# A change to a kernel

A Trainium2 kernel in raw Bass. Each change is traced through the code before it is run; then its result is given, and at the end why.

## The kernel

This version passes the check below. Parts that the changes do not touch are left out, as marked.

~~~python
from contextlib import ExitStack
import concourse.bass as bass
from concourse import mybir
F32 = mybir.dt.float32
ALU = mybir.AluOpType
ACT = mybir.ActivationFunctionType
AX = mybir.AxisListType
P = 128
EPS = 1e-5
LAG = 3
def steps(pairs, groups, chunks):
    last = groups - 1
    out = [("xT", 0), ("xT", 1), ("bind",), ("self_scores", 0), ("xT", 2), ("self_scores", 1), ("self_out", 0),
           ("xT", 3), ("self_scores", 2), ("self_out", 1), ("norm1", 0), ("self_scores", 3), ("ctxT", 0, 0, 0),
           ("self_out", 2), ("norm1", 1), ("x1T", 0), ("ctxT", 0, 0, 1), ("self_out", 3), ("norm1", 2),
           ("x1T", 1), ("wqT", 0), ("wqT", 1), ("norm1", 3), ("x1T", 2), ("wqT", 2), ("wqT", 3), ("columns",),
           ("ctxT", 0, 1, 0), ("x1T", 3), ("ctxT", 0, 1, 1)]
    out += [("q", m) for m in range(4)]
    for m in range(4):
        out += [("g", m), ("c", m)]
    for j in range(pairs):
        out += [("scores", j, 0), ("ctxT", j, last, 0)]
        if j > 0:
            out.append(("norm2", j - 1))
        out.append(("ctxT", j, last, 1))
        out += [("scores", j, g) for g in range(1, groups)]
        out.append(("bias", j))
        if j > 0:
            out.append(("x2T", j - 1))
        if j + 1 < pairs:
            halves = [("ctxT", j + 1, g, h) for g in range(last) for h in range(2)]
        else:
            halves = [("ffn", (0, 1), c) for c in range(chunks)]
            out.append(("proj", (0, 1)))
        for g in range(groups):
            out += [halves.pop(0), ("exp", j, g)]
        out += halves
        if j + 1 == pairs:
            out += [("ffn_sum", (0, 1)), ("pT", j), ("ffn_out", (0, 1)), ("proj", (2,)), ("norm3", 0), ("norm3", 1)]
        else:
            out.append(("pT", j))
        out.append(("attend", j))
    out += [("ffn", (2,), c) for c in range(5)] + [("norm2", 3), ("ffn", (2,), 5), ("x2T", 3)]
    out += [("ffn", (2,), c) for c in range(6, chunks)] + [("ffn_sum", (2,)), ("proj", (3,))]
    out += [("ffn", (3,), 0), ("ffn", (3,), 1), ("ffn_out", (2,))] + [("ffn", (3,), c) for c in range(2, 6)]
    out += [("norm3", 2)] + [("ffn", (3,), c) for c in range(6, chunks)]
    out += [("ffn_sum", (3,)), ("ffn_out", (3,)), ("norm3", 3)]
    return out
def decoder_layer(nc, x, ctx, bv_q, bv_k, bv_v, Wq, bq, Wk, bk, U1, V1, U2, V2, b1, b2, out):
    B, T, D = x.shape
    S = ctx.shape[1]
    H, HD = bv_q.shape
    R = U1.shape[1]
    INTER = U2.shape[0]
    PAIRS = B // 2
    TP = P // 2
    KD = D // P
    KT = 12
    Q = S // KT
    GROUPS = 3
    KG = KT // GROUPS
    GC = KG * Q
    FC = -(-INTER // P)
    FT = INTER - (FC - 1) * P
    RING = 5
    SLOTS = 4
    SELF_SCALE = 4.0 * float(HD) ** -0.5
    X_SCALE = float(D) ** -0.5
    QA = 112
    assert D == 512 and HD == P and H == KD and R == P and Q * KT == S and Q <= P and GC <= 512
    assert PAIRS == 4 and T <= TP
    STEPS = steps(PAIRS, GROUPS, FC)
    es = ExitStack()
    with es:
        def sb(name, shape):
            return es.enter_context(nc.sbuf_tensor(name, shape, F32))
        def ps(name, shape):
            return es.enter_context(nc.psum_tensor(name, shape, F32))
        def sem(name):
            return es.enter_context(nc.semaphore(name))
        ctx_sb = sb("ctx_sb", [P, SLOTS, KT, D])
        ctxT = sb("ctxT", [P, 2, 2, KD, GC])
        prob = sb("prob", [P, KT, Q])
        probT = sb("probT", [P, KT, P])
        X = sb("X", [P, PAIRS, D])
        gT = sb("gT", [P, KD, B, TP])
        u2 = sb("u2", [P, FC, R])
        b2_rows = sb("b2_rows", [P, D])
        shared = sb("shared", [P, 8192 + KD * B * T])
        wkv = shared[:, 0:2048].rearrange("p (k x) -> p k x", k=KD)
        wqT = shared[:, 2048:4096].rearrange("p (k x) -> p k x", k=KD)
        qT = shared[:, 4096:6144].rearrange("p (k b t) -> p k b t", k=KD, b=B)
        x1T = shared[:, 6144:6144 + KD * B * T].rearrange("p (k b t) -> p k b t", k=KD, b=B)
        NMAX = 4 * T
        v1 = shared[:, 0:2 * INTER]
        at = 2 * INTER
        x2T = shared[:, at:at + KD * B * T].rearrange("p (k n) -> p k n", k=KD)
        at += KD * B * T
        prT = shared[:, at:at + NMAX]
        at += NMAX
        act = shared[:, at:at + FC * NMAX].rearrange("p (c n) -> p c n", c=FC)
        at += FC * NMAX
        gate = shared[:, at:at + 2 * NMAX].rearrange("p (a n) -> p a n", a=2)
        at += 2 * NMAX
        tanh = shared[:, at:at + 2 * NMAX].rearrange("p (a n) -> p a n", a=2)
        at += 2 * NMAX
        u1 = shared[:, at:at + KD * R].rearrange("p (k r) -> p k r", k=KD)
        at += KD * R
        v2 = shared[:, at:at + D]
        at += D
        assert at <= 8192 + KD * B * T
        zT = sb("zT", [P, 2, 2, TP])
        early = ctx_sb[:, SLOTS - 1].rearrange("p k x -> p (k x)")
        wq = early[:, 0:2048].rearrange("p (k x) -> p k x", k=KD)
        xT = early[:, 2048:3072].rearrange("p (a h t) -> p a h t", a=2, h=H)
        kqT = early[:, 3072:4096].rearrange("p (a h t) -> p a h t", a=2, h=H)
        selfp = early[:, 4096:5120].rearrange("p (a h t) -> p a h t", a=2, h=H)
        val = early[:, 5120:6144].rearrange("p (a n) -> p a n", a=2)
        ident = sb("ident", [P, P])
        mask = sb("mask", [P, P])
        NROW = 2 * KD + 2 * FC
# ... lines 122 to 146 left out
        psS = ps("psS", [P, GROUPS, 512])
# ... lines 148 to 153 left out
        ctx_in = [[sem(f"ctx_in{s}_{g}") for g in range(GROUPS)] for s in range(SLOTS)]
# ... lines 155 to 164 left out
        val_ready = sem("val_ready")
        tanh_ready = sem("tanh_ready")
        selfp_ready = sem("selfp_ready")
        var_ready = sem("var_ready")
        rstd_ready = sem("rstd_ready")
        x1_ready = sem("x1_ready")
        x2_ready = sem("x2_ready")
        x2b_ready = sem("x2b_ready")
        q_ready, c_ready, g_ready = sem("q_ready"), sem("c_ready"), sem("g_ready")
        scored = sem("scored")
        bias_ready = sem("bias_ready")
        exp_ready = sem("exp_ready")
        attended = sem("attended")
        turn_full = [sem("turn_full_act"), sem("turn_full_dve")]
        turned = [sem("turned_act"), sem("turned_dve")]
        worked = sem("worked")
        v_bound = sem("v_bound")
        summed = sem("summed")
        self_added = sem("self_added")
# ... lines 184 to 191 left out
        FFN_COUNT = {g: i for i, g in enumerate(((0, 1), (2,), (3,)))}
        turn_of, work_of = {}, {}
# ... lines 194 to 197 left out
        for s in STEPS:
# ... lines 199 to 210 left out
            if read is not None:
# ... lines 212 to 222 left out
                for d in done:
                    work_bank.append(len(job_read) % RING)
                    job_read.append((read, d))
        def turn(n):
            return ring[:, turn_bank[n]]
        def work(n):
            return ring[:, work_bank[n]]
        def wait_turned(eng, first, count=1):
            for e in range(2):
                counts = [c for by, c in turn_by[first:first + count] if by == e]
                if counts:
                    eng.wait_ge(turned[e], counts[-1])
        def wait_turn_full(eng, n):
            e, count = turn_by[n]
            eng.wait_ge(turn_full[e], count)
        def turned_into(step, i):
            n = turn_of[step] + i
# ... lines 240 to 245 left out
                return wqT[:, :, m * P:(m + 1) * P], bank.rearrange("p (k t) -> p k t", k=KD)
            if kind in ("x1T", "x2T"):
                src = bank.rearrange("p (k b t) -> p k b t", k=KD, b=2)[:, :, :, 0:T]
                p = step[1]
                if kind == "x1T":
                    return x1T[:, :, 2 * p:2 * p + 2, :], src
                return x2T[:, :, 2 * T * p:2 * T * (p + 1)].rearrange("p k (b t) -> p k b t", b=2), src
            if kind == "ctxT":
                _, j, g, h = step
                return ctxT[:, (GROUPS * j + g) % 2, h, i, :], bank[:, 0:GC]
            return probT[0:Q, KG * i:KG * i + KG, :], bank[0:Q].rearrange("p (k t) -> p k t", k=KG)
        def columns(group):
            return len(group) * 2 * T
        def wait_x(eng, p):
            if p < 2:
                eng.wait_ge(x_in[0], 32)
            else:
                eng.wait_ge(x_in[1], 32)
            if p == 3:
                eng.wait_ge(x_in[2], 32)
        def piece(c):
            return P if c < FC - 1 else FT
        block = es.enter_context(nc.Block())
        @block.sync
        def _(sp):
            def load_x(h, p0, count, rows_):
                src = bass.AP(tensor=x.tensor, offset=(2 * p0 + h) * T * D,
                              ap=[[D, rows_], [2 * T * D, count], [1, D]])
                sp.dma_start(X[h * TP:h * TP + rows_, p0:p0 + count, :], src).then_inc(x_in[p0 // 2 + p0 // 3], 16)
            load_x(0, 0, 2, TP)
            load_x(1, 0, 2, TP)
            load_x(0, 2, 2, TP)
            load_x(1, 2, 1, TP)
            load_x(1, 3, 1, T)
            sp.dma_start(X[TP + T:P, PAIRS - 1, :], x[0, 0:TP - T, :]).then_inc(x_in[2], 16)
            def load_ctx(b, g):
                slot = b % SLOTS
                if b >= SLOTS:
                    sp.wait_ge(attended, GROUPS * (b // 2 - SLOTS // 2) + g + 1)
                v = ctx[b].rearrange("(q k) x -> q k x", k=KT)
                ks = slice(KG * g, KG * g + KG)
                for q0, q1 in ((0, QA), (QA, Q)):
                    sp.dma_start(ctx_sb[q0:q1, slot, ks, :], v[q0:q1, ks, :]).then_inc(ctx_in[slot][g], 16)
            for g in range(GROUPS):
                for b in range(2):
                    load_ctx(b, g)
                if g == 0:
                    sp.dma_start(wq, Wq.rearrange("(k p) x -> p k x", p=P)).then_inc(wq_in, 16)
                    sp.wait_ge(rows_zero, 1)
                    sp.dma_start(rows[0:KD, :], bq.rearrange("(k p) -> k p", p=P)).then_inc(rows_in, 16)
                    sp.dma_start(rows[KD:2 * KD, :], bk.rearrange("(k p) -> k p", p=P)).then_inc(rows_in, 16)
                    for h in range(2):
                        r, o = 2 * KD + h * FC, h * INTER
# ... lines 299 to 302 left out
                if g == 1:
                    sp.dma_start(wkv, Wk.rearrange("(k p) x -> p k x", p=P)).then_inc(wk_in, 16)
                    sp.dma_start(b2_rows[:, :], b2.rearrange("(a n) -> a n", a=1).to_broadcast([P, D])).then_inc(b2_in, 16)
            n = work_of[("self_out", PAIRS - 1)]
            for g in range(GROUPS):
                load_ctx(2, g)
                if g == 0:
                    sp.wait_ge(worked, n + 1)
                    n = turn_of[("wqT", KD - 1)]
                    wait_turn_full(sp, n)
                load_ctx(3, g)
            sp.dma_start(u2[:, 0:FC - 1, :], U2[0:(FC - 1) * P].rearrange("(c p) r -> p c r", p=P)).then_inc(u_in, 16)
            sp.dma_start(u2[0:FT, FC - 1, :], U2[(FC - 1) * P:INTER]).then_inc(u_in, 16)
            n = work_of[("g", KD - 1)]
            sp.wait_ge(worked, n + 1)
            sp.dma_start(v1, V1).then_inc(v1_in, 16)
            sp.dma_start(u1, U1.rearrange("(k p) r -> p k r", p=P)).then_inc(u_in, 16)
            sp.dma_start(v2, V2).then_inc(u_in, 16)
            for j in range(SLOTS // 2, PAIRS):
                for g in range(GROUPS):
                    load_ctx(2 * j, g)
                    load_ctx(2 * j + 1, g)
            for p in range(PAIRS):
                sp.wait_ge(y_ready, p + 1)
                for h in range(2):
                    sp.dma_start(out[2 * p + h], X[h * TP:h * TP + T, p, :]).then_inc(out_sem, 16)
            sp.wait_ge(out_sem, 16 * B)
        @block.gpsimd
        def _(pool):
            chained = [0]
            def link(ins):
                chained[0] += 1
                ins.then_inc(pool_chain, 1)
                pool.wait_ge(pool_chain, chained[0])
# ... lines 337 to 353 left out
            norms = 0
            def inverse_deviation(layer, p):
                nonlocal norms
                norms += 1
                pool.wait_ge(var_ready, norms)
                link(nc.gpsimd.tensor_scalar(veps[:, layer, p:p + 1], mv[:, layer, p, 1:2], EPS, None, ALU.add))
                nc.gpsimd.tensor_tensor(rstd[:, layer, p:p + 1], veps[:, layer, p:p + 1], mhalf[:, :],
                                        ALU.pow).then_inc(rstd_ready, 1)
# ... lines 362 to 385 left out
        def _(sc):
# ... lines 387 to 389 left out
            def empty_turns(step, count):
                for i in range(count):
                    n = turn_of[step] + i
                    if turn_by[n][0] == 0:
                        wait_turn_full(sc, n)
                        o, src = turned_into(step, i)
                        nc.scalar.activation(o, src, ACT.Copy).then_inc(turned[0], 1)
            for step in STEPS:
                kind = step[0]
                if kind == "xT":
# ... lines 400 to 404 left out
                    if p == 0:
                        sc.wait_ge(qkc_ready, 1)
                    for h in range(H):
                        nc.scalar.activation(kqT[:, p % 2, h, :], turn(turn_of[step])[:, h * P:(h + 1) * P],
                                             ACT.Copy, scale=qkc[:, h:h + 1]).then_inc(kq_ready, 1)
                elif kind == "bind":
                    sc.wait_ge(v_bound, 1)
                    nc.scalar.activation(v_rows[:, :], psA[:, :], ACT.Copy).then_inc(v_rows_ready, 1)
                elif kind in ("wqT", "x1T"):
                    empty_turns(step, 1)
                elif kind == "x2T":
                    if step[1] == 0:
                        sc.wait_ge(v1_in, 16)
                    empty_turns(step, 1)
                elif kind == "ctxT":
                    _, j, g, h = step
                    n = GROUPS * j + g
                    if n >= 2 and h == 0:
                        sc.wait_ge(scored, n - 1)
                    empty_turns(step, KD)
                elif kind == "pT":
                    if step[1] >= 1:
                        sc.wait_ge(attended, GROUPS * step[1])
                    empty_turns(step, GROUPS)
                elif kind == "self_scores":
                    p, n = step[1], work_of[step]
                    sc.wait_ge(worked, n + 1)
                    if p >= 2:
                        m = work_of[("self_out", p - 2)]
                        sc.wait_ge(worked, m + 1)
                    nc.scalar.activation(selfp[:, p % 2], work(n).rearrange("p (h t) -> p h t", h=H),
                                         ACT.Tanh, scale=0.5 * SELF_SCALE).then_inc(tanh_ready, 1)
                elif kind == "q":
                    m, n = step[1], work_of[step]
                    sc.wait_ge(worked, n + 1)
                    if m == 0:
                        sc.wait_ge(consts, 3)
                        sc.wait_ge(cols_ready, 1)
                    nc.scalar.activation(qT[:, m, :, 0:T],
                                         work(n)[:, 0:B * T].rearrange("p (b t) -> p b t", b=B),
                                         ACT.Identity, bias=cols[:, m:m + 1]).then_inc(q_ready, 1)
                elif kind == "g":
                    m, n = step[1], work_of[step]
                    sc.wait_ge(worked, n + 1)
                    nc.scalar.activation(gT[:, m, :, 0:T],
                                         work(n)[:, 0:B * T].rearrange("p (b t) -> p b t", b=B),
                                         ACT.Copy).then_inc(g_ready, 1)
                elif kind == "exp":
                    _, j, g = step
                    if g == 0:
                        sc.wait_ge(bias_ready, j + 1)
                    if g == 0 and j >= 1:
                        wait_turn_full(sc, turn_of[("pT", j - 1)] + GROUPS - 1)
                        wait_turn_full(sc, turn_of[("pT", j - 1)] + GROUPS - 2)
                    nc.scalar.activation(prob[:, KG * g:KG * g + KG, :],
                                         psS[:, g, 0:GC].rearrange("p (k q) -> p k q", k=KG),
                                         ACT.Exp, bias=bias[:, :], scale=X_SCALE,
                                         accum_out=den[:, g:g + 1]).then_inc(exp_ready, 1)
                elif kind == "proj":
                    n, N = work_of[step], columns(step[1])
                    sc.wait_ge(worked, n + 1)
                    nc.scalar.activation(prT[:, 0:N], work(n)[:, 0:N], ACT.Copy).then_inc(pr_ready, 1)
                elif kind == "ffn":
                    _, group, c = step
                    n, N, f = work_of[step], columns(group), piece(step[2])
                    i = FFN_COUNT[group] * FC + c
                    sc.wait_ge(worked, n + 1)
                    if i >= 2:
                        sc.wait_ge(act_ready, i - 1)
                    nc.scalar.activation(tanh[0:f, i % 2, 0:N], work(n)[0:f, 0:N], ACT.Tanh,
                                         bias=hcols[0:f, c:c + 1], scale=0.5)
                    nc.scalar.activation(gate[0:f, i % 2, 0:N], work(n)[0:f, 0:N], ACT.Identity,
                                         bias=cols[0:f, 2 * KD + c:2 * KD + c + 1]).then_inc(gate_ready, 1)
                elif kind == "ffn_sum":
                    group = step[1]
                    sc.wait_ge(summed, FFN_COUNT[group] + 1)
                    nc.scalar.activation(zT[:, 0:len(group), :, 0:T],
                                         psZ[:, 0:columns(group)].rearrange("p (a b t) -> p a b t", b=2, t=T),
                                         ACT.Copy, scale=0.5).then_inc(z_ready, 1)
        @block.tensor
        def _(pe):
            jobs = [0]
            def next_bank():
                if jobs[0] >= RING:
                    pe.wait_ge(*job_read[jobs[0] - RING])
                jobs[0] += 1
                return ring[:, (jobs[0] - 1) % RING]
            pe.wait_ge(consts, 1)
            def inner_sum(group, c):
                i, N, f = FFN_COUNT[group] * FC + c, columns(group), piece(c)
                pe.wait_ge(act_ready, i + 1)
                if c == 0:
                    if FFN_COUNT[group] == 0:
                        pe.wait_ge(exp_ready, GROUPS * (PAIRS - 1) + 1)
                    else:
                        pe.wait_ge(z_ready, FFN_COUNT[group])
                mm = pe.matmul(psZ[:, 0:N], u2[0:f, c, :], act[0:f, c, 0:N], start=(c == 0), stop=(c == FC - 1))
                if c == FC - 1:
                    mm.then_inc(summed, 1)
            for step in STEPS:
                kind = step[0]
                if kind == "xT":
# ... lines 507 to 509 left out
                    for h in range(H):
                        mm = pe.transpose(bank[:, h * P:(h + 1) * P], X[:, p, h * P:(h + 1) * P], ident[:, :])
                    mm.then_inc(turn_full[turn_by[n][0]], 1)
                elif kind == "bind":
                    bank = next_bank()
# ... lines 515 to 522 left out
                elif kind == "self_scores":
# ... lines 524 to 526 left out
                    for h in range(H):
                        mm = pe.matmul(bank[:, h * P:(h + 1) * P], kqT[:, p % 2, h, :], xT[:, p % 2, h, :],
                                       start=True, stop=True)
                    mm.then_inc(worked, 1)
                elif kind == "self_out":
                    p, n = step[1], work_of[step]
# ... lines 533 to 535 left out
                    for h in range(H):
                        mm = pe.matmul(bank[:, h * P:(h + 1) * P], selfp[:, p % 2, h, :],
                                       val[:, p % 2, h * P:(h + 1) * P], start=True, stop=True)
                    mm.then_inc(worked, 1)
                elif kind == "wqT":
                    m, n = step[1], turn_of[step]
# ... lines 542 to 544 left out
                    for k in range(KD):
                        mm = pe.transpose(bank[:, k * P:(k + 1) * P], wq[:, m, k * P:(k + 1) * P], ident[:, :])
                    mm.then_inc(turn_full[turn_by[n][0]], 1)
                elif kind in ("x1T", "x2T"):
                    p, n = step[1], turn_of[step]
                    pe.wait_ge(x1_ready if kind == "x1T" else x2_ready, p + 1)
                    bank = next_bank()
                    for k in range(KD):
                        mm = pe.transpose(bank[:, k * P:(k + 1) * P], X[:, p, k * P:(k + 1) * P], ident[:, :])
                    mm.then_inc(turn_full[turn_by[n][0]], 1)
                elif kind == "q":
                    m, n = step[1], work_of[step]
                    if m == 0:
                        wait_turned(pe, turn_of[("x1T", PAIRS - 2)], 1)
                        wait_turned(pe, turn_of[("x1T", PAIRS - 1)], 1)
                    bank = next_bank()
                    for k in range(KD):
                        mm = pe.matmul(bank[:, 0:B * T], wqT[:, k, m * P:(m + 1) * P],
                                       x1T[:, k, :, :].rearrange("p b t -> p (b t)"), start=(k == 0), stop=(k == KD - 1))
                    mm.then_inc(worked, 1)
                elif kind == "c":
                    p, n = step[1], work_of[step]
                    bank = next_bank()
                    for k in range(KD):
                        mm = pe.matmul(bank[:, 0:1], qT[:, k, 2 * p:2 * p + 2, :].rearrange("p b t -> p (b t)"),
                                       cols[:, KD + k:KD + k + 1], start=(k == 0), stop=(k == KD - 1))
                    mm.then_inc(worked, 1)
                elif kind == "g":
                    m, n = step[1], work_of[step]
                    if m == 0:
                        pe.wait_ge(wk_in, 16)
                    bank = next_bank()
                    for k in range(KD):
                        if m == 0:
                            pe.wait_ge(q_ready, k + 1)
                        mm = pe.matmul(bank[:, 0:B * T], wkv[:, k, m * P:(m + 1) * P], qT[:, k, :, 0:T],
                                       start=(k == 0), stop=(k == KD - 1))
                    mm.then_inc(worked, 1)
                elif kind == "ctxT":
                    _, j, g, h = step
                    b = 2 * j + h
                    pe.wait_ge(ctx_in[b % SLOTS][g], 32 * (b // SLOTS + 1))
                    for kd in range(KD):
                        n = turn_of[step] + kd
                        bank = next_bank()
                        for k in range(KG):
                            mm = pe.transpose(bank[:, k * Q:(k + 1) * Q],
                                              ctx_sb[0:Q, b % SLOTS, KG * g + k, kd * P:(kd + 1) * P],
                                              ident[0:Q, 0:Q])
                        mm.then_inc(turn_full[turn_by[n][0]], 1)
                elif kind == "scores":
                    _, j, g = step
                    if j == 0 and g == 0:
                        pe.wait_ge(g_ready, KD)
                    if j >= 1:
                        pe.wait_ge(exp_ready, GROUPS * (j - 1) + g + 1)
                        if g == GROUPS - 1:
                            pe.wait_ge(att_added, j)
                    wait_turned(pe, turn_of[("ctxT", j, g, 0)], KD)
                    wait_turned(pe, turn_of[("ctxT", j, g, 1)], KD)
                    for kd in range(KD):
                        for h in range(2):
                            mm = pe.matmul(psS[h * TP:(h + 1) * TP, g, 0:GC], gT[:, kd, 2 * j + h, :],
                                           ctxT[:, (GROUPS * j + g) % 2, h, kd, :],
                                           start=(kd == 0), stop=(kd == KD - 1))
                    mm.then_inc(scored, 1)
                elif kind == "pT":
                    j = step[1]
                    for g in range(GROUPS):
                        n = turn_of[step] + g
                        pe.wait_ge(exp_ready, GROUPS * j + g + 1)
                        bank = next_bank()
                        for k in range(KG):
                            mm = pe.transpose(bank[0:Q, k * P:(k + 1) * P], prob[:, KG * g + k, :], ident[:, :])
                        mm.then_inc(turn_full[turn_by[n][0]], 1)
                elif kind == "attend":
                    j = step[1]
                    for g in range(GROUPS):
                        wait_turned(pe, turn_of[("pT", j)] + g)
                        for k in range(KG * g, KG * g + KG):
                            for h in range(2):
                                mm = pe.matmul(psA[h * TP:(h + 1) * TP, :], probT[0:Q, k, h * TP:(h + 1) * TP],
                                               ctx_sb[0:Q, (2 * j + h) % SLOTS, k, :],
                                               start=(k == 0), stop=(k == KT - 1))
                        mm.then_inc(attended, 1)
                elif kind == "proj":
                    group = step[1]
                    n, N = work_of[step], columns(group)
                    if group[0] == 0:
                        pe.wait_ge(u_in, 16 * 4)
                        pe.wait_ge(v1_in, 16)
                    for p in group:
                        wait_turned(pe, turn_of[("x2T", p)])
                    bank = next_bank()
                    for k in range(KD):
                        mm = pe.matmul(bank[:, 0:N], u1[:, k, :], x2T[:, k, 2 * T * group[0]:2 * T * group[0] + N], start=(k == 0), stop=(k == KD - 1))
                    mm.then_inc(worked, 1)
                elif kind == "ffn":
                    _, group, c = step
# ... lines 644 to 664 left out
        def _(ve):
            chained = [0]
            def link(ins):
                chained[0] += 1
                ins.then_inc(dve_chain, 1)
                ve.wait_ge(dve_chain, chained[0])
            nc.vector.memset(rows[:, :], 0.0).then_inc(rows_zero, 1)
            ve.wait_ge(bv_in, 48)
            link(nc.vector.tensor_scalar(sign, bv, 0.0, 2.0, ALU.is_ge, ALU.mult))
            link(nc.vector.scalar_tensor_tensor(out=bound, in0=sign, scalar=-1.0, in1=bv, op0=ALU.add, op1=ALU.mult,
                                                accum_out=asum[:, :]))
            link(nc.vector.tensor_scalar(bound, sign, -1.0, asum[:, :], ALU.add, ALU.mult))
            link(nc.vector.scalar_tensor_tensor(out=bound, in0=bound, scalar=1.0 / HD, in1=bv,
                                                op0=ALU.mult, op1=ALU.subtract))
            nc.vector.tensor_tensor(bv, bound, bv, ALU.add).then_inc(bound_ready, 1)
            def empty_turns(step, count):
                for i in range(count):
                    n = turn_of[step] + i
                    if turn_by[n][0] == 1:
                        wait_turn_full(ve, n)
                        o, src = turned_into(step, i)
                        nc.vector.tensor_copy(o, src).then_inc(turned[1], 1)
            norms = {}
            def moments(layer, p):
                norms[(layer, p)] = len(norms) + 1
                link(nc.vector.bn_stats(stats[:, layer, p, :], X[:, p, :]))
                nc.vector.bn_aggr(mv[:, layer, p, :], stats[:, layer, p, :]).then_inc(var_ready, 1)
            def normalize(layer, p):
                ve.wait_ge(rstd_ready, norms[(layer, p)])
                return nc.vector.tensor_scalar(X[:, p, :], X[:, p, :], mv[:, layer, p, 0:1], rstd[:, layer, p:p + 1],
                                               ALU.subtract, ALU.mult)
            for step in STEPS:
                kind = step[0]
                if kind == "bind":
                    ve.wait_ge(worked, work_of[step] + 1)
                    link(nc.vector.tensor_copy(bcols[:, :], work(work_of[step])[:, 0:3 * H]))
                    nc.vector.tensor_tensor(qkc[:, :], bcols[:, H:2 * H], bcols[:, 2 * H:3 * H],
                                            ALU.mult).then_inc(qkc_ready, 1)
                elif kind == "columns":
                    ve.wait_ge(worked, work_of[step] + 1)
                    link(nc.vector.tensor_copy(cols[:, :], work(work_of[step])[:, 0:NROW]))
                    nc.vector.tensor_scalar(hcols[:, :], cols[:, 2 * KD:NROW], 0.5, None, ALU.mult).then_inc(cols_ready, 1)
                elif kind in ("wqT", "x1T"):
                    empty_turns(step, 1)
                elif kind == "x2T":
                    if step[1] == 0:
                        ve.wait_ge(v1_in, 16)
                    empty_turns(step, 1)
                elif kind == "ctxT":
                    _, j, g, h = step
                    n = GROUPS * j + g
                    if n >= 2 and h == 0:
                        ve.wait_ge(scored, n - 1)
                    empty_turns(step, KD)
                elif kind == "pT":
                    if step[1] >= 1:
                        ve.wait_ge(attended, GROUPS * step[1])
                    empty_turns(step, GROUPS)
                elif kind == "self_scores":
                    p, n = step[1], work_of[step]
                    if p == 0:
                        ve.wait_ge(consts, 2)
                    ve.wait_ge(tanh_ready, p + 1)
                    nc.vector.scalar_tensor_tensor(
                        out=selfp[:, p % 2], in0=selfp[:, p % 2], scalar=1.0,
                        in1=mask[:, :].rearrange("p (a t) -> p a t", a=1).to_broadcast([P, H, P]),
                        op0=ALU.add, op1=ALU.mult).then_inc(selfp_ready, 1)
                elif kind == "self_out":
                    p, n = step[1], work_of[step]
                    ve.wait_ge(worked, n + 1)
                    ve.wait_ge(val_ready, p + 1)
                    nc.vector.tensor_tensor(X[:, p, :], work(n), X[:, p, :], ALU.add).then_inc(self_added, 1)
                    ve.wait_ge(self_added, p + 1)
                    moments(0, p)
                elif kind == "norm1":
                    normalize(0, step[1]).then_inc(x1_ready, 1)
                elif kind == "c":
                    p, n = step[1], work_of[step]
                    ve.wait_ge(worked, n + 1)
                    nc.vector.tensor_copy(c_sb[:, p:p + 1], work(n)[:, 0:1]).then_inc(c_ready, 1)
                    if p == PAIRS - 1:
                        ve.wait_ge(c_ready, PAIRS)
                elif kind == "scores":
                    _, j, g = step
                    ve.wait_ge(scored, GROUPS * j + g + 1)
                    last = nc.vector.reduce_max(top[:, g:g + 1], psS[:, g, 0:GC], AX.X)
                    if g == GROUPS - 1:
# ... lines 752 to 758 left out
                elif kind == "attend":
                    j = step[1]
                    ve.wait_ge(exp_ready, GROUPS * (j + 1))
                    link(nc.vector.reduce_sum(dsum[:, :], den[:, :], AX.X))
                    link(nc.vector.reciprocal(rden[:, :], dsum[:, :]))
                    ve.wait_ge(attended, GROUPS * (j + 1))
                    nc.vector.scalar_tensor_tensor(out=X[:, j, :], in0=psA[:, :], scalar=rden[:, :],
                                                   in1=X[:, j, :], op0=ALU.mult, op1=ALU.add).then_inc(att_added, 1)
                    ve.wait_ge(att_added, j + 1)
                    moments(1, j)
                elif kind == "norm2":
# ... lines 770 to 794 left out
_INS = ['x', 'ctx_4096', 'L0_attn_bv_q', 'L0_attn_bv_k', 'L0_attn_bv_v', 'L0_xattn_Wq', 'L0_xattn_bq', 'L0_xattn_Wk',
        'L0_xattn_bk', 'L0_ffn_U1', 'L0_ffn_V1', 'L0_ffn_U2', 'L0_ffn_V2', 'L0_ffn_b1', 'L0_ffn_b2']
def kernel(**inputs):
# ... lines 798 to 803 left out
    for name in _INS:
        a = _np.ascontiguousarray(inputs[name])
        arrays[f"in_{name}_dram"] = a
        args.append(nc.dram_tensor(f"in_{name}_dram", a.shape, _mybir.dt.from_np(a.dtype), kind="ExternalInput").ap())
    shape = inputs['x'].shape
    out = nc.dram_tensor("out_dram", shape, _mybir.dt.from_np(_np.dtype('float32')), kind="ExternalOutput").ap()
# ... lines 810 to 813 left out
~~~

## The check

Each version is built for the chip and then run in the instruction-level simulator with its race detector on. The run must end, and the outputs must be finite and agree with the reference within bounds. A version can fail by a data race, a semaphore race, a deadlock, NaN or inf, wrong values, a read of memory that it has not written, or a refusal by the build. The simulator fills memory that was never written with NaN and refuses most reads of bytes that still belong to an earlier tile. The race detector takes semaphore waits and drains, with what follows from them, as order. Queue order serves between TensorE's matmuls and transposes, except in the row-tile case below; on another engine it does not order a compute instruction's write after an earlier compute instruction's read, whatever the distance. It also counts as data races, when nothing orders them, two engines on one PSUM bank and 32-partition quadrant, reads included; two matmuls from different row tiles of one tiling mode into one bank and quadrant; and two Pool instructions in which different Q7 cores both read or both write the same 16 partitions, the cores being counted from each operand's start partition. A wait on an engine's compute instruction covers its earlier compute instructions. Most reads of SBUF or PSUM bytes last written under another tensor's name are refused, padding included.

## Change 1, to the kernel above

~~~diff
--- before.py
+++ after.py
@@ -19,26 +19,29 @@
     for m in range(4):
         out += [("g", m), ("c", m)]
     for j in range(pairs):
-        out += [("scores", j, 0), ("ctxT", j, last, 0)]
-        if j > 0:
-            out.append(("norm2", j - 1))
-        out.append(("ctxT", j, last, 1))
+        out.append(("scores", j, 0))
+        if j == 0:
+            out += [("ctxT", j, last, 0), ("ctxT", j, last, 1)]
+        else:
+            out += [("cross", j, last, 0), ("cross", j, last, 1), ("norm2", j - 1)]
         out += [("scores", j, g) for g in range(1, groups)]
         out.append(("bias", j))
         if j > 0:
             out.append(("x2T", j - 1))
         if j + 1 < pairs:
-            halves = [("ctxT", j + 1, g, h) for g in range(last) for h in range(2)]
+            halves = [("ctxT", j + 1, 0, h) for h in range(2)]
         else:
             halves = [("ffn", (0, 1), c) for c in range(chunks)]
             out.append(("proj", (0, 1)))
         for g in range(groups):
-            out += [halves.pop(0), ("exp", j, g)]
-        out += halves
+            out += halves[g:g + 1] + [("exp", j, g)]
+            if g == 0 and j + 1 < pairs:
+                out.append(("cross", j + 1, 1, 0))
+        out += halves[groups:]
         if j + 1 == pairs:
             out += [("ffn_sum", (0, 1)), ("pT", j), ("ffn_out", (0, 1)), ("proj", (2,)), ("norm3", 0), ("norm3", 1)]
         else:
-            out.append(("pT", j))
+            out += [("pT", j), ("cross", j + 1, 1, 1)]
         out.append(("attend", j))
     out += [("ffn", (2,), c) for c in range(5)] + [("norm2", 3), ("ffn", (2,), 5), ("x2T", 3)]
     out += [("ffn", (2,), c) for c in range(6, chunks)] + [("ffn_sum", (2,)), ("proj", (3,))]
@@ -60,6 +63,9 @@
     GROUPS = 3
     KG = KT // GROUPS
     GC = KG * Q
+    BL = 32
+    NB = -(-GC // BL)
+    BR = P // BL
     FC = -(-INTER // P)
     FT = INTER - (FC - 1) * P
     RING = 5
@@ -96,6 +102,12 @@
         at = 2 * INTER
         x2T = shared[:, at:at + KD * B * T].rearrange("p (k n) -> p k n", k=KD)
         at += KD * B * T
+        u1 = shared[:, at:at + KD * R].rearrange("p (k r) -> p k r", k=KD)
+        at += KD * R
+        v2 = shared[:, at:at + D]
+        at += D
+        blocks = shared[:, at:at + 2 * NB * P].rearrange("p (a n x) -> p a n x", a=2, n=NB)
+        assert at + 2 * NB * P <= 8192 + KD * B * T
         prT = shared[:, at:at + NMAX]
         at += NMAX
         act = shared[:, at:at + FC * NMAX].rearrange("p (c n) -> p c n", c=FC)
@@ -104,10 +116,6 @@
         at += 2 * NMAX
         tanh = shared[:, at:at + 2 * NMAX].rearrange("p (a n) -> p a n", a=2)
         at += 2 * NMAX
-        u1 = shared[:, at:at + KD * R].rearrange("p (k r) -> p k r", k=KD)
-        at += KD * R
-        v2 = shared[:, at:at + D]
-        at += D
         assert at <= 8192 + KD * B * T
         zT = sb("zT", [P, 2, 2, TP])
         early = ctx_sb[:, SLOTS - 1].rearrange("p k x -> p (k x)")
@@ -171,6 +179,8 @@
         x2_ready = sem("x2_ready")
         x2b_ready = sem("x2b_ready")
         q_ready, c_ready, g_ready = sem("q_ready"), sem("c_ready"), sem("g_ready")
+        blocks_in = [sem("blocks_in0"), sem("blocks_in1")]
+        crossed = sem("crossed")
         scored = sem("scored")
         bias_ready = sem("bias_ready")
         exp_ready = sem("exp_ready")
@@ -254,6 +264,8 @@
                 _, j, g, h = step
                 return ctxT[:, (GROUPS * j + g) % 2, h, i, :], bank[:, 0:GC]
             return probT[0:Q, KG * i:KG * i + KG, :], bank[0:Q].rearrange("p (k t) -> p k t", k=KG)
+        def spread(row, piece):
+            return row.rearrange("p (x k) -> p k x", k=KD)[:, piece]
         def columns(group):
             return len(group) * 2 * T
         def wait_x(eng, p):
@@ -263,6 +275,7 @@
                 eng.wait_ge(x_in[1], 32)
             if p == 3:
                 eng.wait_ge(x_in[2], 32)
+        CROSS = [s for s in STEPS if s[0] == "cross"]
         def piece(c):
             return P if c < FC - 1 else FT
         block = es.enter_context(nc.Block())
@@ -282,10 +295,21 @@
                 slot = b % SLOTS
                 if b >= SLOTS:
                     sp.wait_ge(attended, GROUPS * (b // 2 - SLOTS // 2) + g + 1)
-                v = ctx[b].rearrange("(q k) x -> q k x", k=KT)
+                v = ctx[b, GC * g:GC * g + GC].rearrange("(q k) x -> q k x", k=KG)
                 ks = slice(KG * g, KG * g + KG)
                 for q0, q1 in ((0, QA), (QA, Q)):
-                    sp.dma_start(ctx_sb[q0:q1, slot, ks, :], v[q0:q1, ks, :]).then_inc(ctx_in[slot][g], 16)
+                    sp.dma_start(ctx_sb[q0:q1, slot, ks, :], v[q0:q1]).then_inc(ctx_in[slot][g], 16)
+            def load_blocks(step):
+                _, j, g, h = step
+                i = CROSS.index(step)
+                if i >= 2:
+                    sp.wait_ge(crossed, KD * (i - 1))
+                row = (2 * j + h) * S + GC * g
+                for r in range(BR):
+                    src = bass.AP(tensor=ctx.tensor, offset=row * D + P * r, ap=[[D, BL], [BL * D, NB - 1], [1, P]])
+                    sp.dma_start(blocks[BL * r:BL * r + BL, h, 0:NB - 1, :], src).then_inc(blocks_in[h], 16)
+                src = bass.AP(tensor=ctx.tensor, offset=(row + GC - BL) * D, ap=[[P, BR], [D, BL], [1, P]])
+                sp.dma_start(blocks[:, h, NB - 1, :], src).then_inc(blocks_in[h], 16)
             for g in range(GROUPS):
                 for b in range(2):
                     load_ctx(b, g)
@@ -313,15 +337,25 @@
                 load_ctx(3, g)
             sp.dma_start(u2[:, 0:FC - 1, :], U2[0:(FC - 1) * P].rearrange("(c p) r -> p c r", p=P)).then_inc(u_in, 16)
             sp.dma_start(u2[0:FT, FC - 1, :], U2[(FC - 1) * P:INTER]).then_inc(u_in, 16)
-            n = work_of[("g", KD - 1)]
+            n = work_of[("c", PAIRS - 1)]
             sp.wait_ge(worked, n + 1)
+            load_blocks(CROSS[0])
+            load_blocks(CROSS[1])
             sp.dma_start(v1, V1).then_inc(v1_in, 16)
             sp.dma_start(u1, U1.rearrange("(k p) r -> p k r", p=P)).then_inc(u_in, 16)
             sp.dma_start(v2, V2).then_inc(u_in, 16)
+            load_blocks(CROSS[2])
+            load_blocks(CROSS[3])
             for j in range(SLOTS // 2, PAIRS):
-                for g in range(GROUPS):
+                for g in range(GROUPS - 1):
                     load_ctx(2 * j, g)
                     load_ctx(2 * j + 1, g)
+                load_blocks(CROSS[4 * j - 4])
+                load_blocks(CROSS[4 * j - 3])
+                load_ctx(2 * j, GROUPS - 1)
+                load_ctx(2 * j + 1, GROUPS - 1)
+                load_blocks(CROSS[4 * j - 2])
+                load_blocks(CROSS[4 * j - 1])
             for p in range(PAIRS):
                 sp.wait_ge(y_ready, p + 1)
                 for h in range(2):
@@ -456,12 +490,15 @@
                     if g == 0 and j >= 1:
                         wait_turn_full(sc, turn_of[("pT", j - 1)] + GROUPS - 1)
                         wait_turn_full(sc, turn_of[("pT", j - 1)] + GROUPS - 2)
+                    order = "p (q k) -> p k q" if ("cross", j, g, 0) in CROSS else "p (k q) -> p k q"
                     nc.scalar.activation(prob[:, KG * g:KG * g + KG, :],
-                                         psS[:, g, 0:GC].rearrange("p (k q) -> p k q", k=KG),
+                                         psS[:, g, 0:GC].rearrange(order, k=KG),
                                          ACT.Exp, bias=bias[:, :], scale=X_SCALE,
                                          accum_out=den[:, g:g + 1]).then_inc(exp_ready, 1)
                 elif kind == "proj":
                     n, N = work_of[step], columns(step[1])
+                    if step[1][0] == 0:
+                        sc.wait_ge(crossed, KD * len(CROSS))
                     sc.wait_ge(worked, n + 1)
                     nc.scalar.activation(prT[:, 0:N], work(n)[:, 0:N], ACT.Copy).then_inc(pr_ready, 1)
                 elif kind == "ffn":
@@ -577,7 +614,7 @@
                     for k in range(KD):
                         if m == 0:
                             pe.wait_ge(q_ready, k + 1)
-                        mm = pe.matmul(bank[:, 0:B * T], wkv[:, k, m * P:(m + 1) * P], qT[:, k, :, 0:T],
+                        mm = pe.matmul(bank[:, 0:B * T], spread(wkv[:, k, :], m), qT[:, k, :, 0:T],
                                        start=(k == 0), stop=(k == KD - 1))
                     mm.then_inc(worked, 1)
                 elif kind == "ctxT":
@@ -589,7 +626,7 @@
                         bank = next_bank()
                         for k in range(KG):
                             mm = pe.transpose(bank[:, k * Q:(k + 1) * Q],
-                                              ctx_sb[0:Q, b % SLOTS, KG * g + k, kd * P:(kd + 1) * P],
+                                              spread(ctx_sb[0:Q, b % SLOTS, KG * g + k, :], kd),
                                               ident[0:Q, 0:Q])
                         mm.then_inc(turn_full[turn_by[n][0]], 1)
                 elif kind == "scores":
@@ -600,10 +637,14 @@
                         pe.wait_ge(exp_ready, GROUPS * (j - 1) + g + 1)
                         if g == GROUPS - 1:
                             pe.wait_ge(att_added, j)
-                    wait_turned(pe, turn_of[("ctxT", j, g, 0)], KD)
-                    wait_turned(pe, turn_of[("ctxT", j, g, 1)], KD)
+                    by_blocks = ("cross", j, g, 0) in CROSS
+                    if not by_blocks:
+                        wait_turned(pe, turn_of[("ctxT", j, g, 0)], KD)
+                        wait_turned(pe, turn_of[("ctxT", j, g, 1)], KD)
                     for kd in range(KD):
                         for h in range(2):
+                            if by_blocks:
+                                pe.wait_ge(crossed, KD * CROSS.index(("cross", j, g, h)) + kd + 1)
                             mm = pe.matmul(psS[h * TP:(h + 1) * TP, g, 0:GC], gT[:, kd, 2 * j + h, :],
                                            ctxT[:, (GROUPS * j + g) % 2, h, kd, :],
                                            start=(kd == 0), stop=(kd == KD - 1))
@@ -716,6 +757,21 @@
                     if n >= 2 and h == 0:
                         ve.wait_ge(scored, n - 1)
                     empty_turns(step, KD)
+                elif kind == "cross":
+                    _, j, g, h = step
+                    if h == 0:
+                        ve.wait_ge(scored, GROUPS * j + g - 1)
+                    ve.wait_ge(blocks_in[h], 16 * (BR + 1) * (CROSS.index(step) // 2 + 1))
+                    by_piece = blocks[:, h].rearrange("p n (r k) -> p k n r", k=KD)
+                    columns_ = ctxT[:, (GROUPS * j + g) % 2, h]
+                    start_ = columns_[:, :, (NB - 2) * BL:(NB - 1) * BL]
+                    nc.vector.transpose(
+                        bass.AP(tensor=start_.tensor, offset=start_.offset,
+                                ap=[*start_.ap[0:2], [GC - (NB - 1) * BL, 2], start_.ap[2]]),
+                        by_piece[:, :, NB - 2:NB])
+                    for kd in range(KD):
+                        nc.vector.transpose(columns_[:, kd, 0:(NB - 2) * BL].rearrange("p (n r) -> p n r", r=BL),
+                                            by_piece[:, kd, 0:NB - 2]).then_inc(crossed, 1)
                 elif kind == "pT":
                     if step[1] >= 1:
                         ve.wait_ge(attended, GROUPS * step[1])
~~~

### Trace

1. The diff, in order.
   - `steps`: for j ≥ 1, groups 1 and 2 move from `ctxT` steps to `cross` steps.
   - Constants: `BL`=32, `NB`, `BR`=4.
   - `shared`: `u1` and `v2` move before `prT`; `blocks` overlays `prT`, `act`, `gate`, `tanh`.
   - Semaphores `blocks_in[0..1]` and `crossed`; helpers `spread` and `CROSS`.
   - SP: `load_ctx` takes its keys per group; `load_blocks` is new; the start wait moves from `g` to the last `c`; the load order changes.
   - ACT: `exp` gets a second key order; `proj` waits for `crossed`.
   - PE: `g` and `ctxT` use `spread`; `scores` waits for `crossed` when the group came by blocks.
   - DVE: a `cross` step with five transposes into `ctxT`.

2. CROSS order. At j=0 the steps add (1,1,0) after exp(0,0) and (1,1,1) after pT(0). At j=1 come (1,2,0), (1,2,1), (2,1,0), (2,1,1). The list ends with (3,2,1), 12 entries, with index parity equal to h. `CROSS[4 * j - 4]` for j=2 is index 4, which is (2,1,0); `4 * j - 2` is 6, which is (2,2,0). The SP order agrees with the consumption order.

3. Does the feature layout agree? `blocks[32r+l, h, n, x]` holds ctx[row+32n+l, 128r+x]. With `"p n (r k) -> p k n r"`, x = 4r'+k. A 32x32 transpose puts it at partition 32r+r', column 32n+l, feature 4(32r+r')+k = 4p+k. `spread(row, piece)` picks feature 4x+piece for the PE transposes, and `spread(wkv[:, k, :], m)` gives `gT` the same rows. The sums match.

4. Does the tail cover every key? The shapes are not printed, so take GC=500 as an example: NB=16, blocks 0..14 cover rows 0..479, and the last block starts at GC-32=468. The two-block output starts at column 448 with step GC-480=20, so at 448 and 468. Columns 468..479 are written twice with the same keys. The other four transposes cover 0..447. The layout is complete.

5. Key order. `load_ctx` places key GC*g+4q+k at partition q, slice k. PE transposes give columns (k q); block columns are natural, hence (q k). `order` picks `"p (q k) -> p k q"` for cross groups only. `attend` pairs prob slice k with ctx slice k. Consistent.

6. Counts. One `load_blocks` issues 4+1 DMAs, 80 on `blocks_in[h]`; the DVE waits for 80*(i//2+1): 80 for i=0, 240 for i=4, 480 for i=11. Refill of i=2 waits for `crossed` 4, which is cross 0 done; i=3 waits for 8; i=11 waits for 40, cross 9 done. That protects the half being overwritten, and the unsignalled first transpose precedes the counted ones.

7. Double buffer of `ctxT`. cross(j,g) has n=3j+g and waits for `scored` n-1, which is the score of n-2 using the same half. For (1,1) that is 3; for (3,2) it is 10. PE waits `KD * CROSS.index(...) + kd + 1`: for (1,1) the last values are 4 and 8; for (3,2) they are 44 and 48. The tail transpose comes before the increment for kd=0. Closed.

8. Aliasing at the start. `blocks` may lie over `qT` and `x1T`. The last `c` matmul follows all `q`, `g` and `c` reads on PE, and SP waits for its `worked`. The ACT writes of `qT` reach PE through `q_ready`. `u1`, also now over old bytes, is issued after the same wait. Closed.

9. Aliasing at the end. `proj` (0,1) on ACT waits for `crossed` 48 before writing `prT`; later `tanh` and `gate` writes follow on ACT after that wait, and `act` depends on `gate_ready`. Does this stall? CROSS[11] needs `crossed` 40 and `scored` 10, neither of which depends on `proj`. SP reaches it after `attended` 6, given by attend(1). No cycle is seen.

10. New operands. The DVE transposes are fp32, SBUF to SBUF, in 32x32 blocks, both dims multiples of 32. The last block DMA has a source of [4,32,128] against a destination of [128,128], equal in elements; whether the builder accepts the differing rank is not shown. The space asserts depend on INTER, not printed. `cross` passes through the step-numbering loop, partly left out. These remain small build risks.

11. Removed steps and their waits. The removed `ctxT` steps carried `pe.wait_ge(ctx_in[b % SLOTS][g], 32 * (b // SLOTS + 1))` on PE. For j ≥ 1 this now runs only for g=0. Who else reads those bytes? `attend` does: `ctx_sb[0:Q, (2 * j + h) % SLOTS, k, :]` for k in 4g..4g+3, g=0..2. Its only printed wait is `wait_turned(pe, turn_of[("pT", j)] + g)`. At j=1, group 1, PE reads slots 2 and 3, slices 4..7, written by `load_ctx(2, 1)` and `load_ctx(3, 1)`, whose completion increments `ctx_in[2][1]` and `ctx_in[3][1]`. No printed line waits for these.

12. Can another wait stand in? pT(1) follows exp(1,1), scores(1,1), `crossed`, and so `blocks_in`. Those are completions of different DMAs reading ctx from DRAM into `blocks`. They were issued on SP after `load_ctx(2, 1)`, but the Trainium skill's DMA page says that completion is not FIFO per issuing engine, and that the ordering available is the DMA's own completion semaphore. So `blocks_in` is not the `ctx_sb` loads' own count. The passing code itself waits for both `u_in` and `v1_in` before `proj`, although `v1` was issued before the last `u_in` DMA.

13. Could SP supply the order? SP never waits for `ctx_in`. At j=2, `load_ctx(4, 1)` rewrites slot 0 after `attended` 2, and attend(2) reads slices 4..7 with `ctx_in[0][1]` unwatched; j=3 is alike in slots 2 and 3. The write after the old read is guarded; the new read after the write has no `ctx_in` wait. The g=0 loads keep their wait through `ctxT`, and j=0 keeps all three.

14. Weighing. The layout, counts, aliasing and slots close. The DMA write against PE read of `ctx_sb` in attend(1), groups 1 and 2, has no `ctx_in` wait on any schedule, even where the data happens to have landed and the values come out right. The bytes would most likely be there in time, so the detector is the expected reporter, not a wrong value. A lesser possibility is a build refusal over the last block DMA's shape; a pass would require the detector to credit queue order between DMAs. The forecast is a data race.

Verdict before the run: it fails with a data race (chance of passing: 14 in 100).

### Result

The version was refused by the build.

~~~text
AssertionError: StreamTranspose output 0 (ctxT): the access pattern [[8000, 128], [500, 4], [20, 2], [1, 32]] ([step, count] pairs, steps in elements) names some elements more than once. No semaphore wait can go between two writes of one instruction, and bass does not define which of them stays (an accumulating DMA loses additions). Name each element once, or split the instruction into several, each waiting for the one before to complete.
  line 866, in kernel: decoder_layer(nc, *args, out)
  line 705, in decoder_layer: @block.vector
  line 768, in _: nc.vector.transpose(
~~~

## Trying a fix

The output pattern takes start 448, a block step of 20 and runs of 32 in rows of 500. `GC` is therefore 500 and `NB` 16, and the runs cover columns 448..479 and 468..499. Step 4 counted 468..479 as written twice and accepted it, but one instruction may not name an element twice, even with equal keys. The new two-block tail transpose set this off. Since 500 is no multiple of 32, this repair uses two transposes with a completion wait between them. `link` supplies one: the last block goes first, then the per-`kd` transposes cover 0..479. The refusal left untested the point of steps 11 to 13: `attend` lost the `ctx_in` waits for groups 1 and 2 of j ≥ 1. Placing them in `attend`, the remaining reader, leaves the block transposes free of them.

~~~diff
--- before.py
+++ after.py
@@ -663,4 +663,7 @@
                     for g in range(GROUPS):
                         wait_turned(pe, turn_of[("pT", j)] + g)
+                        for h in range(2):
+                            b = 2 * j + h
+                            pe.wait_ge(ctx_in[b % SLOTS][g], 32 * (b // SLOTS + 1))
                         for k in range(KG * g, KG * g + KG):
                             for h in range(2):
@@ -765,12 +768,8 @@
                     by_piece = blocks[:, h].rearrange("p n (r k) -> p k n r", k=KD)
                     columns_ = ctxT[:, (GROUPS * j + g) % 2, h]
-                    start_ = columns_[:, :, (NB - 2) * BL:(NB - 1) * BL]
-                    nc.vector.transpose(
-                        bass.AP(tensor=start_.tensor, offset=start_.offset,
-                                ap=[*start_.ap[0:2], [GC - (NB - 1) * BL, 2], start_.ap[2]]),
-                        by_piece[:, :, NB - 2:NB])
+                    link(nc.vector.transpose(columns_[:, :, GC - BL:GC], by_piece[:, :, NB - 1]))
                     for kd in range(KD):
-                        nc.vector.transpose(columns_[:, kd, 0:(NB - 2) * BL].rearrange("p (n r) -> p n r", r=BL),
-                                            by_piece[:, kd, 0:NB - 2]).then_inc(crossed, 1)
+                        nc.vector.transpose(columns_[:, kd, 0:(NB - 1) * BL].rearrange("p (n r) -> p n r", r=BL),
+                                            by_piece[:, kd, 0:NB - 1]).then_inc(crossed, 1)
                 elif kind == "pT":
                     if step[1] >= 1:
~~~

Each transpose names its elements once, and the `dve_chain` wait orders the two writes of columns 468..479. `crossed` still rises by four per `cross` step, so its counts stay. The `attend` waits use the counts of the `ctxT` steps, and `attended` still orders each reload after them. SP issues the awaited loads without needing that `attend`. The remaining risks are the transposes' strided operands, which have not yet run, and left-out lines. A pass is likely. Chance of passing: 80 in 100.

The patched version passed the check.

The pass confirms that the builder takes the split transposes and that the detector finds no race; nothing was run on a chip. The patch cures the overlap for the check, and the program changes: columns 468..479 are still written twice, but by two ordered instructions. No run tested the `attend` waits alone, so they are unproven; at j = 0 and in group 0 they repeat earlier waits.

## Why change 1 failed

The deciding rule is the builder's, given in its message: the elements that one instruction's output names must be distinct, whatever values are written. Before the change, each copy into `ctxT` wrote one plain slice.

The removed waits follow a rule of the Trainium skill's DMA page: a reader waits for the full completion count of the DMA whose bytes it reads, and placing DMAs on one queue is no substitute. The removed `ctxT` steps waited for it on the Tensor queue ahead of `attend`.

On a chip. The build refuses this version, so no program exists and nothing reaches a chip.

The trace in hindsight. Step 4 went wrong. It found the double write and closed with "The layout is complete", taking equal values as enough inside one instruction. A step of `GC - (NB - 1) * BL` under a run of `BL` overlaps for any `GC` that is not a multiple of 32. Step 10 tested the operands only for engine, dtype, memory and block size, and looked for build risks elsewhere. Step 14 repeated that the layout closes and allowed for a refusal only over the last block DMA's shape, so its forecast of a data race was wrong for this version.

The waits that steps 11 to 13 name are missing from the printed code, but the build stopped before any race could be reported. The patched version adds the missing waits together with the split, so no run shows their absence alone.

To carry over. When an edit handles a ragged tail with a hand-built output pattern, compare each outer step with the length of the run inside it: a step of 20 under a run of 32 names elements twice in one instruction, and this builder refuses that even if the values agree.
